# A change to a kernel

A Trainium2 kernel in Tile for eight cores. Each change is traced through the code before it is run; then its result is given, and at the end why.

## The inputs

From the reference program:

~~~python
kernel_name = 'mk_seq_postln_d2_jaxref_r8_20d063'
~~~

The reference program's inputs, by name, type and shape, before any split over the cores:

~~~text
L0_attn_x: bfloat16 [1, 2048, 256]
L0_attn_Wq: bfloat16 [256, 256]
L0_attn_bq: bfloat16 [256]
L0_attn_Wk: bfloat16 [64, 256]
L0_attn_bk: bfloat16 [64]
L0_attn_Wv: bfloat16 [64, 256]
L0_attn_bv: bfloat16 [64]
L0_attn_Wo: bfloat16 [256, 256]
L0_attn_bo: bfloat16 [256]
L0_ffn_gate_w: bfloat16 [256, 768]
L0_ffn_up_w: bfloat16 [256, 768]
L0_ffn_down_w: bfloat16 [768, 256]
L0_ffn_gate_scale: bfloat16 [768]
L0_ffn_up_scale: bfloat16 [768]
L0_ffn_down_scale: bfloat16 [256]
L1_attn_wq: bfloat16 [256, 256]
L1_attn_wk: bfloat16 [256, 256]
L1_attn_wv: bfloat16 [256, 256]
L1_attn_wo: bfloat16 [256, 256]
L1_ffn_w_gate: bfloat16 [1024, 256]
L1_ffn_w_up: bfloat16 [1024, 256]
L1_ffn_w_down: bfloat16 [256, 1024]
~~~

## The kernel

This version passes the check below. Parts that the changes do not touch are left out, as marked.

~~~python
import numpy as np
import ml_dtypes
import concourse.bass as bass
from concourse import mybir
ALL = ("core_a", "core_b", "hbm")
ACT = mybir.ActivationFunctionType
OP = mybir.AluOpType
BF = mybir.dt.bfloat16
F32 = mybir.dt.float32
GROUPS = [list(range(8))]
SHIFT0 = 59.0
BUDGET = 768
FILL = 768
BIG = 1e30
DMAX = 1e34
def input_shard_spec():
    return {
        "L0_ffn_gate_w": (None, ALL),
        "L0_ffn_up_w": (None, ALL),
        "L0_ffn_down_w": (ALL, None),
        "L0_ffn_gate_scale": (ALL,),
        "L0_ffn_up_scale": (ALL,),
        "L1_attn_wq": (ALL, None),
        "L1_attn_wk": (ALL, None),
        "L1_attn_wv": (ALL, None),
        "L1_ffn_w_gate": (ALL, None),
        "L1_ffn_w_up": (ALL, None),
        "L1_ffn_w_down": (None, ALL),
    }
def _constants():
    ident = np.eye(128, dtype=np.float32)
# ... lines 32 to 55 left out
    for c in range(8):
        pos = 8 * np.arange(256) + c
        ang = pos[None, :] * np.repeat(inv, 2)[:, None]
        cos, sin = np.cos(ang), np.sin(ang)
        per[c, :, 0:256] = np.tile(np.concatenate([cos, sin], 0), (4, 1))
        per[c, :, 256:512] = np.tile(cos, (8, 1))
        per[c, :, 512:768] = np.tile(sin, (8, 1))
        key = 8 * np.arange(16)[None, :] + np.arange(8)[:, None]
        for p in range(128):
            k = p % 32
            if k < 16:
                per[c, p, 768:896] = np.where(key > 8 * k + c, -BIG, 0.0).reshape(128)
    sel = np.zeros((16, 16, 128), np.float32)
    for h in range(16):
        sel[h, h] = -1.0
    mx = np.zeros((8, 128, 576), np.float32)
    for i in range(4):
        mx[:, 32 * i : 32 * i + 16, 16 * i : 16 * i + 16] = np.eye(16)
        mx[:, 32 * i + 16, 0 : 16 * i] = 1.0
        mx[:, 32 * i : 32 * i + 16, 64 + 128 * i : 192 + 128 * i] = per[:, 0:16, 768:896]
        mx[:, 32 * i + 16, 64 + 128 * i : 192 + 128 * i] = -BIG
    bf = ml_dtypes.bfloat16
    return cst.astype(bf), per.astype(bf), msk, sel.astype(bf), mx.astype(bf)
def _units(p):
    full = [(j, 64) for j in range(4 * p)]
    d = [(4 * p + i, 64 - 16 * i) for i in range(4)]
    if p == 0:
        return [[d[0], d[3]], [d[1], d[2]]]
    us = [full[i : i + 2] for i in range(0, len(full) - 4, 2)]
    return us + [[f, g] for f, g in zip(full[-4:], (d[2], d[1], d[3], d[0]))]
def kernel(tc, ins, outs):
# ... lines 87 to 91 left out
    sel_d = nc.inline_tensor(sel_np, name="sel")
# ... lines 93 to 95 left out
    with ExitStack() as es:
        cp = es.enter_context(tc.sbuf_pool(name="cp", bufs=1))
        wp = es.enter_context(tc.sbuf_pool(name="wp", bufs=3))
        pp = es.enter_context(tc.sbuf_pool(name="pp", bufs=6))
        ps = es.enter_context(tc.psum_pool(name="ps", bufs=3))
        po = es.enter_context(tc.psum_pool(name="po", bufs=1))
        pm = es.enter_context(tc.psum_pool(name="pm", bufs=1))
        KT0 = [cp.tile([128, 8, 128], BF, name=f"KT0_{h}") for h in range(2)]
        VA0 = [cp.tile([128, 8, 68], BF, name=f"VA0_{h}") for h in range(2)]
        W0 = cp.tile([128, 8, 640], BF, name="W0")
        A1 = cp.tile([128, 8, 192], BF, name="A1")
        G1 = cp.tile([128, 8, 768], BF, name="G1")
        CH = [(0, 0, 128), (1, 0, 128)]
        KT1 = [cp.tile([128, 8, 2, n], BF, name=f"KT1_{c}") for c, (_, _, n) in enumerate(CH)]
        VA1 = [cp.tile([128, n // 16, 272], BF, name=f"VA1_{c}") for c, (_, _, n) in enumerate(CH)]
        OU = [cp.tile([128, 8, 256], BF, name=f"ou_{h}") for h in range(2)]
        FL = cp.tile([1, 8, 16], BF, name="FL")
        KT1x = [cp.tile([128, 8, 2, n], BF, name=f"KT1x_{c}") for c, (_, _, n) in enumerate(CH)]
        VA1x = [cp.tile([128, n // 16, 272], BF, name=f"VA1x_{c}") for c, (_, _, n) in enumerate(CH)]
        OUx = [cp.tile([128, 8, 256], BF, name=f"oux_{h}") for h in range(2)]
# ... lines 116 to 122 left out
        nsem = [0]
        def send(dst, src, pat="R p f -> S p R f", **kw):
            k = nsem[0]
            nsem[0] += 1
            i = cc.remote_dma_broadcast_einops(dst, src, remote_sem=cc.sems[k], repeat=pat, **kw)
            cc.wait_inc(cc.sems[k], i, acquire=[dst])
        xo = cp.tile([128, 2, 256], BF, name="xo")
        xv = ins["L0_attn_x"][0].rearrange("(h i c) f -> c i h f", h=2, c=8)
        cst = cp.tile([128, 832], BF, name="cst_sb")
        wkv = cp.tile([64, 2, 256], BF, name="wkv")
        per = cp.tile([128, 896], BF, name="per_sb")
        wq = cp.tile([128, 2, 256], BF, name="wq")
        bk = cp.tile([64, 1], BF, name="bk")
        bq = cp.tile([128, 2], BF, name="bq")
        brow = cp.tile([1, 320], BF, name="brow")
        wo0 = cp.tile([128, 2, 256], BF, name="wo0")
        f0 = cp.tile([128, 640], BF, name="f0")
        srow = cp.tile([1, 448], BF, name="srow")
        a1 = cp.tile([128, 256], BF, name="a1")
        wo1 = cp.tile([128, 2, 256], BF, name="wo1")
        g1 = cp.tile([128, 2, 256], BF, name="g1")
        d1 = cp.tile([128, 2, 128], BF, name="d1")
        msk = cp.tile([128, 2], F32, name="msk_sb")
        v0 = cp.tile([128, 2, 4, 17], BF, name="v0")
        v1 = [cp.tile([128, 16, 17], BF, name=f"v1_{h}") for h in range(2)]
        ones = cp.tile([1, 128], BF, name="ones")
# ... lines 149 to 165 left out
        def later(**kw):
            d = nc.sync.dma_start(**kw)
            tc.add_manual_dep(
                d.ins, last.ins.name, mybir.DependencyInfo(mybir.DependencyClass.NoSync, mybir.DependencyReason.DATA), reason="loads needed first"
            )
# ... lines 171 to 192 left out
        pro.enter_context(tc.manual_schedule())
        ident = cst[:, 0:128]
        pk = cst[0:64, 128:256]
        pq = cst[:, 256:768]
# ... lines 197 to 199 left out
        mhalf = cp.tile([128, 1], F32, name="mhalf")
        nc.gpsimd.memset(mhalf[:], -0.5)
        O = po.tile([128, 512], F32, name="O")
        nc.vector.memset(O[:], 0.0)
        cols = [0]
        def mm(out, **kw):
            r = kw["rhs"].shape
            n = 1
            for d in r[1:]:
                n *= d
            cols[0] += n
            nc.tensor.matmul(out, **kw)
        def tr(out, in_, idn):
            cols[0] += in_.shape[0]
            nc.tensor.transpose(out, in_, idn)
        def s_tile(nm):
            return ps.tile([128, 2, 512], F32, name=nm, tag="S")
        def m_tile(nm, shape=(128, 512), dt=F32):
            return pm.tile(list(shape), dt, name=nm, tag="M")
        wqT = cp.tile([128, 2, 8, 128], BF, name="wqT")
        def wq_prep(ch):
            wqp = s_tile("wqp")
            for kt in range(2):
                nc.tensor.matmul(wqp[:, kt, :], lhsT=wq[:, kt, 128 * ch : 128 * ch + 128], rhs=pq, start=True, stop=True)
            for kt in range(2):
                nc.scalar.copy(wqT[:, ch, :, 64 * kt : 64 * kt + 64], wqp[:, kt, :].rearrange("p (a b) -> p a b", a=8))
# ... lines 226 to 231 left out
        wkvT = cp.tile([128, 384], BF, name="wkvT")
# ... lines 233 to 238 left out
        xT = cp.tile([128, 2, 256], BF, name="xT")
# ... lines 240 to 242 left out
        bvk = cp.tile([128, 65], F32, name="bvk")
        nc.vector.tensor_copy(bvk[:], wt[:, 1, 0:65])
        kp = s_tile("kp")
        K0 = cp.tile([128, 256], BF, name="K0")
# ... lines 247 to 262 left out
        fA = cp.tile([128, 640], BF, name="fA")
        fB = cp.tile([128, 640], F32, name="fB")
        fa_ = cp.tile([128, 640], BF, name="fabs")
        fQ = cp.tile([128, 640], F32, name="fQ")
        fW = cp.tile([128, 640], BF, name="fW")
        fS = cp.tile([128, 448], F32, name="fS")
# ... lines 269 to 286 left out
        Qr = cp.tile([128, 4, 256], BF, name="Qr")
        def q_rope(q0, n, q_ps):
# ... lines 289 to 308 left out
            for qp, rs_ in q_ps:
                m = len(rs_)
                qa = wp.tile([128, 2, 256], BF, name="qa")
# ... lines 312 to 320 left out
        KJ0 = [cp.tile([128, 8, 8, 16], BF, name=f"KJ0_{h}") for h in range(2)]
        def kj0(h):
            nc.vector.tensor_copy(KJ0[h][:], KT0[h][:].rearrange("p r (j i) -> p j r i", j=8))
# ... lines 324 to 328 left out
        woT0 = cp.tile([128, 2, 256], BF, name="woT0")
        woT1 = cp.tile([128, 2, 256], BF, name="woT1")
        xb = cp.tile([128, 2, 256], F32, name="xb")
        A1c = cp.tile([128, 2, 3, 256], BF, name="A1c")
        def prep_q(p):
            if p == 2:
                kj0(1)
                yield 0.0, True, None
            for rs_ in (range(0, 2), range(2, 4)):
                q_rope(64 * p, 64, [(m_tile("qsb")[:, 0:256], rs_)])
                yield 0.9, True, 0.8
        def prep():
            f0_scale()
            yield 0.0, True, 0.8
            wo0p = cp.tile([128, 2, 2, 128], BF, name="wo0p")
# ... lines 344 to 359 left out
            a1T = cp.tile([128, 192], BF, name="a1T")
# ... lines 361 to 363 left out
        def prep_g():
            g1p = m_tile("g1p", (128, 6, 128), BF)
            for w in range(2):
                for ch in range(2):
                    tr(g1p[:, 2 * w + ch, :], g1[:, w, 128 * ch : 128 * ch + 128], ident)
            for oc in range(2):
                tr(g1p[:, 4 + oc, :], d1[:, oc, :], ident)
            g1T = cp.tile([128, 768], BF, name="g1T")
            nc.vector.tensor_copy(g1T[:, 0:512], g1p[:, 0:4].rearrange("p a b -> p (a b)"))
            nc.vector.tensor_scalar(g1T[:, 512:768], g1p[:, 4:6].rearrange("p a b -> p (a b)"), 0.5, None, op0=OP.mult)
            send(G1[:], g1T[:])
            yield 0.0, True, 1.6
        def prep_a():
            for ch in range(2):
                nc.vector.tensor_copy(
                    A1c[:, ch].rearrange("p w (r f) -> p w r f", r=8),
                    A1[:].rearrange("p r (k w f) -> p k w r f", k=2, w=3)[:, ch],
                )
                yield 0.9, False, None
        def prep_late():
            wop1 = m_tile("wop1", (128, 2, 256), BF)
            for oc in range(2):
                for sp in range(2):
                    tr(wop1[:, sp, 128 * oc : 128 * oc + 128], wo1[:, oc, 128 * sp : 128 * sp + 128], ident)
            nc.vector.tensor_copy(woT1[:], wop1[:])
            yield 0.0, True, 1.0
        class Bg:
            def __init__(self):
                self.t, self.mfree, self.lock, self.gens = 0.0, 0.0, None, []
            def add(self, gen, delay=0.0, need=True):
                self.gens.append([gen, self.t + delay, need])
                return gen
            def step(self, e):
                try:
                    d, need, m = next(e[0])
                except StopIteration:
                    self.gens.remove(e)
                    if self.lock is e[0]:
                        self.lock = None
                    return
                e[1], e[2] = self.t + d, need
                if m == "hold":
                    self.lock = e[0]
                else:
                    if self.lock is e[0]:
                        self.lock = None
                    if m is not None:
                        self.mfree = self.t + m
            def slot(self, budget):
                c0 = cols[0]
                while cols[0] - c0 < budget:
                    for e in self.gens:
                        free = True if self.lock is e[0] else self.lock is None and self.t >= self.mfree
                        if self.t >= e[1] - 1e-6 and (free or not e[2]):
                            break
                    else:
                        break
                    self.step(e)
                return cols[0] - c0
            def drain_lock(self):
                self.step(next(e for e in self.gens if e[0] is self.lock))
            def drain(self, gen):
                while any(e[0] is gen for e in self.gens):
                    e = next((e for e in self.gens if self.lock is e[0]), None)
                    if e is None:
                        e = next(e for e in self.gens if e[0] is gen)
                    self.step(e)
        bg = Bg()
        KJ1 = [cp.tile([128, 2, n // 16, 8, 16], BF, name=f"KJ1_{c}") for c, (_, _, n) in enumerate(CH)]
        Qp = [cp.tile([128, 2, 2, 64], BF, name=f"Qp_{p}") for p in range(4)]
        kloc = lambda j: (j // 8, j % 8)
        def qk(layer, p, segs, mT=None):
            Ss = [s_tile("S") for _ in range(2)]
# ... lines 437 to 461 left out
            for j, n in segs:
                if j >= 4 * p:
                    for u in range(2):
                        for i in range(2):
                            g = 2 * u + i
                            pr = slice(32 * g, 32 * g + 32)
                            nc.tensor.matmul(
                                Ss[u][:, i, 4 * off : 4 * off + 4 * n].rearrange("p (r q) -> p r q", r=4)[:, :, 0:16],
                                lhsT=amask[pr, :], rhs=b0[pr, :].rearrange("p (r q) -> p r q", r=4),
                                start=False, stop=True, skip_group_check=True,
                            )
                off += n
            if mT is not None:
                off = 0
                for j, n in segs:
                    for h in range(16):
                        g, b = h // 4, 4 * off + (h % 4) * n
                        nc.tensor.matmul(
                            Ss[g // 2][:, g % 2, b : b + n], lhsT=sel[:, h, :], rhs=mT[:, 64 - n : 64],
                            start=False, stop=True, skip_group_check=True,
                        )
                    off += n
            return Ss, 4 * off
        def ex(S, w, shift):
            P = pp.tile([128, 2, 512], BF, name="P")
            nc.scalar.activation(P[:, :, 0:w], S[:, :, 0:w], ACT.Exp, bias=shift, scale=0.25)
            return P
        def pv(layer, p, segs, Ps, VA1=VA1):
            hf = 256 * (p % 2)
            off = 0
            for j, n in segs:
                if layer == 0:
                    for g in range(4):
                        nc.tensor.matmul(
                            O[32 * g : 32 * g + 17, hf : hf + 256].rearrange("p (r q) -> p r q", r=4)[:, :, 64 - n : 64],
                            lhsT=VA0[j // 8][:, j % 8, 17 * g : 17 * g + 17],
                            rhs=Ps[g // 2][:, g % 2, 4 * off : 4 * off + 4 * n].rearrange("p (r q) -> p r q", r=4),
                            start=j == 0, stop=True, skip_group_check=True,
                        )
                else:
                    c, jj = kloc(j)
                    for s in range(4):
                        for a in range(4):
                            hd = 8 * (s // 2) + 2 * a + s % 2
                            b = 4 * off + s * n
                            nc.tensor.matmul(
                                O[32 * a : 32 * a + 17, hf + 64 * s + 64 - n : hf + 64 * s + 64],
                                lhsT=VA1[c][:, jj, 17 * hd : 17 * hd + 17],
                                rhs=Ps[a // 2][:, a % 2, b : b + n],
                                start=j == 0 and s == 0, stop=True, skip_group_check=True,
                            )
                off += n
        onec = cp.tile([128, 16], BF, name="onec")
        nc.gpsimd.memset(onec[:], 1.0)
        zeros = cp.tile([128, 128], BF, name="zeros")
        nc.gpsimd.memset(zeros[:], 0.0)
        def warm(p, n):
            h = 256 * (p % 2)
            while n > 0:
                m = min(n, 256)
                nc.tensor.matmul(O[:, h : h + m], lhsT=zeros[:], rhs=cst[:, 0:m], start=False, stop=True, skip_group_check=True)
                n -= m
        def warm_s(k):
            t = s_tile("W")
            for i in range(k):
                nc.tensor.matmul(t[:, i % 2, :], lhsT=zeros[:], rhs=cst[:, 0:512], start=True, stop=True)
        pend = []
        def flush():
            while pend:
                pend.pop(0)()
        crit = [False]
        def attention(layer, p, after):
            us = _units(p)
            def slot():
                if crit[0]:
                    warm(p if k > 1 else p - 1, 512)
                    return
                n = bg.slot(BUDGET)
                if n < FILL and (layer, p) not in ((0, 0), (0, 1)):
                    warm(p if k > 1 else p - 1, FILL - n)
            for k, segs in enumerate(us):
                Ss, w = qk(layer, p, segs)
                dt = (2 * w * 0.833 + 50) / 1000
                slot()
                Ps = [ex(Ss[0], w, -SHIFT0 if layer == 0 else 0.0)]
                bg.t += dt
                flush()
                yield dt
                slot()
                Ps.append(ex(Ss[1], w, -SHIFT0 if layer == 0 else 0.0))
                bg.t += dt
                pend.append(lambda segs=segs, Ps=Ps: pv(layer, p, segs, Ps))
                yield dt
            pend.append(after)
        gm = cp.tile([128, 8, 8], F32, name="gm")
        def finalize(p, layer=None):
            hf = 256 * (p % 2)
            Ot = wp.tile([128, 8, 32], F32, name="Ot")
            nc.vector.transpose(Ot[:].rearrange("p a b -> p (a b)"), O[:, hf : hf + 256])
            rc = wp.tile([128, 8], F32, name="rc")
            nc.vector.reciprocal(rc[:], Ot[:, :, 16])
            at = wp.tile([128, 2, 2, 2, 16], BF, name="at")
            Ov = Ot[:].rearrange("p (sp s2 qb) w -> p s2 sp qb w", sp=2, s2=2)
            rv = rc[:].rearrange("p (sp s2 qb) -> p s2 sp qb", sp=2, s2=2)
            for s2 in range(2):
                nc.vector.tensor_tensor(
                    at[:, :, :, s2, :], Ov[:, s2, :, :, 0:16],
                    rv[:, s2].unsqueeze(3).to_broadcast([128, 2, 2, 16]), op=OP.mult,
                )
            aT = wp.tile([128, 2, 64], BF, name="aT", bufs=4)
            nc.vector.transpose(aT[:].rearrange("p a b -> p (a b)"), at[:].rearrange("p a b c d -> p (a b c d)"))
            if layer is not None:
                nc.vector.scalar_tensor_tensor(gm[:, 4 * layer + p, :], rc[:], 100.0, Ot[:, :, 16], op0=OP.mult, op1=OP.max)
            return aT
        I32 = mybir.dt.int32
        def ln(y_ps, pr, res):
            if res is None:
                y = y_ps
            else:
                y = wp.tile([128, 256], F32, name="y")
                nc.vector.tensor_tensor(y[pr], y_ps[pr, 0:256], res, op=OP.add)
            st = wp.tile([128, 6], F32, name="st")
            nc.vector.bn_stats(st[pr], y[pr, 0:256])
            mv = wp.tile([128, 2], F32, name="mv")
            nc.vector.bn_aggr(mv[pr], st[pr])
            rs = wp.tile([128, 1], F32, name="rs")
            ve = wp.tile([128, 1], F32, name="ve")
            nc.vector.tensor_scalar(ve[pr], mv[pr, 1:2], 1e-5, None, op0=OP.add)
            nc.gpsimd.tensor_tensor(rs[pr], ve[pr], mhalf[pr], op=OP.pow)
            xn = wp.tile([128, 256], BF, name="xn", bufs=12)
            nc.vector.tensor_scalar(xn[pr], y[pr, 0:256], mv[pr, 0:1], rs[pr], op0=OP.subtract, op1=OP.mult)
            return xn
        def residual(y_ps, xt, pr):
            for ch in range(2):
                mm(
                    y_ps[pr, 128 * ch : 128 * ch + 128], lhsT=xt[:, ch, 0 : pr.stop - pr.start], rhs=ident,
                    start=ch == 0, stop=False, skip_group_check=True,
                )
        def transp(xn, pr, nr):
            tp = m_tile("tp", (128, 2, 128), BF)
            for ch in range(2):
                tr(tp[:, ch, 0:nr], xn[pr, 128 * ch : 128 * ch + 128], ident[pr, pr])
            xt = wp.tile([128, 2, 128], BF, name="xt", bufs=10)
            nc.vector.tensor_copy(xt[:, :, 0:nr], tp[:, :, 0:nr])
            return xt
        def ffn(xn, xt, pr, nr, W, M, goff, uoff, doff, wide, out):
            rc = 256 // nr
            hh = wp.tile([128, 8, 128], BF, name="hh")
            for k in range(8 // rc):
                def half(dst, off):
                    for R in range(rc):
                        for ch in range(2):
                            mm(
                                dst[:, nr * R : nr * R + nr],
                                lhsT=W[:, rc * k + R, off + ch * M : off + ch * M + M], rhs=xt[:, ch, 0:nr],
                                start=ch == 0, stop=ch == 1,
                            )
                gu = wp.tile([128, 256], F32, name="gu")
                th = wp.tile([128, 256], F32, name="th")
                hv = hh[0:M, rc * k : rc * k + rc, 0:nr]
                if wide:
                    Gt = s_tile("G")
                    gate, up = Gt[0:M, 0, 0:256], Gt[0:M, 1, 0:256]
                    half(up, uoff)
                    half(gate, goff)
                    nc.scalar.copy(gu[0:M], up)
                    nc.scalar.activation(th[0:M], gate, ACT.Tanh, scale=0.5)
                    nc.vector.tensor_tensor(gu[0:M], gu[0:M], gate, op=OP.mult)
                else:
                    gs = wp.tile([128, 256], F32, name="gs")
                    for dst, off in ((gs, goff), (gu, uoff)):
                        Gt = m_tile("G")
                        half(Gt[0:M, 0:256], off)
                        nc.vector.tensor_copy(dst[0:M], Gt[0:M, 0:256])
                        if dst is gs:
                            yield 0.1, True, 0.6
                    nc.scalar.activation(th[0:M], gs[0:M], ACT.Tanh, scale=0.5)
                    nc.vector.tensor_tensor(gu[0:M], gu[0:M], gs[0:M], op=OP.mult)
                nc.vector.scalar_tensor_tensor(
                    hv, th[0:M].rearrange("p (r q) -> p r q", r=rc), 1.0,
                    gu[0:M].rearrange("p (r q) -> p r q", r=rc), op0=OP.add, op1=OP.mult,
                )
                if not wide:
                    yield 0.1, True, 0.6
            y_ps = m_tile("yd_ps")
            if wide:
                residual(y_ps, xt, pr)
            for R in range(8):
                mm(
                    y_ps[pr, 0:256], lhsT=hh[0:M, R, 0:nr], rhs=W[0:M, R, doff : doff + 256],
                    start=R == 0 and not wide, stop=R == 7, skip_group_check=True,
                )
                if R in (1, 4) and not wide:
                    yield 0.1, True, "hold"
            out.append(ln(y_ps, pr, None if wide else xn[pr]))
            yield 2.4, True, 0.9
        def wo_ln(aTs, woT, xt, res, pr, bias=None):
            y_ps = m_tile("y_ps")
            if xt is not None:
                residual(y_ps, xt, pr)
                if bias is not None:
                    mm(y_ps[pr, 0:256], lhsT=ones[:, pr], rhs=bias, start=False, stop=False, skip_group_check=True)
            for p, aT in aTs:
                b = 64 * (p % 2)
                for sp in range(2):
                    mm(
                        y_ps[b : b + 64, 0:256], lhsT=aT[:, sp, :], rhs=woT[:, sp, :],
                        start=sp == 0 and xt is None, stop=sp == 1, skip_group_check=True,
                    )
            return ln(y_ps, pr, None if xt is not None else res)
        X2 = [None] * 2
        pieces = [[0, 1], [2, 3]]
        CH1 = [(0, 0, 128), (1, 0, 64), (1, 64, 64)]
        pieces1 = [[0, 1], [2], [3]]
        aTs = {}
        def chain0(c, KT1=KT1, VA1=VA1):
            h, r0, nr = CH[c]
            pr = slice(r0, r0 + nr)
            fast = c == 1
            x1 = wo_ln(
                [(p, aTs[0, p]) for p in pieces[c]], woT0, xT[:, :, 128 * h : 128 * h + 128] if fast else None,
                xb[pr, h, :], pr, brow[:, 64:320] if fast else None,
            )
            yield 2.4, True, 0.9
            xt = transp(x1, pr, nr)
            yield (0.0 if fast else 0.9), True, 0.8
            o = []
            yield from ffn(x1, xt, pr, nr, W0, 96, 0, 192, 384, fast, o)
            X2[c] = (o[0], xt := transp(o[0], pr, nr))
            yield (0.0 if fast else 0.9), True, 0.8
            J = m_tile("J")
            def proj(w):
                for T in range(2):
                    for ch in range(2):
                        b = (2 * w + T) * nr
                        mm(
                            J[:, b : b + nr], lhsT=A1c[:, ch, w, 128 * T : 128 * T + 128], rhs=xt[:, ch, 0:nr],
                            start=ch == 0, stop=ch == 1,
                        )
            proj(1)
            k1 = wp.tile([128, 256], BF, name="k1")
            nc.vector.tensor_copy(k1[:, 0 : 2 * nr], J[:, 2 * nr : 4 * nr])
            send(KT1[c][:].rearrange("p r t i -> p r (t i)"), k1[:, 0 : 2 * nr])
            if not fast:
                yield 0.8, True, "hold"
            Jv = s_tile("Jv") if fast else None
            if fast:
                for ch in range(2):
                    mm(Jv[pr, 0, 0:256], lhsT=xt[:, ch, 0:nr], rhs=A1c[:, ch, 2, :], start=ch == 0, stop=ch == 1)
                nc.scalar.copy(v1[h][pr, :, 0:16], Jv[pr, 0, 0:256].rearrange("p (a b) -> p a b", a=16))
                send(VA1[c][:], v1[h][pr].rearrange("p g d -> p (g d)"), "R (j i) f -> S (R i) j f", sizes={"j": nr // 16, "i": 16})
            proj(0)
            for p in pieces[c]:
                b = 64 * (p % 2) - r0
                for e in range(2):
                    nc.vector.tensor_scalar(
                        Qp[p][:, :, e, :], J[:, 0 : 2 * nr].rearrange("p (a b) -> p a b", a=2)[:, :, b : b + 64],
                        msk[:, e : e + 1], None, op0=OP.mult,
                    )
            if not fast:
                yield 0.1, True, 1.6
                Jv = m_tile("Jv")
                for ch in range(2):
                    mm(Jv[pr, 0:256], lhsT=xt[:, ch, 0:nr], rhs=A1c[:, ch, 2, :], start=ch == 0, stop=ch == 1)
                nc.vector.tensor_copy(v1[h][pr, :, 0:16], Jv[pr, 0:256].rearrange("p (a b) -> p a b", a=16))
                send(VA1[c][:], v1[h][pr].rearrange("p g d -> p (g d)"), "R (j i) f -> S (R i) j f", sizes={"j": nr // 16, "i": 16})
            yield 3.5, False, 0.8
            for T in range(2):
                nc.vector.tensor_copy(KJ1[c][:, T], KT1[c][:, :, T].rearrange("p r (j i) -> p j r i", i=16))
            yield 0.5, False, None
        ov = outs[0][0].rearrange("(h i c) f -> h i (c f)", h=2, c=8)
        def chain1(c, OU=OU):
            h, r0, nr = CH1[c]
            pr = slice(r0, r0 + nr)
            fast = c == 2
            x3 = wo_ln([(p, aTs[1, p]) for p in pieces1[c]], woT1, X2[h][1][:, :, r0 : r0 + nr] if fast else None, X2[h][0][pr], pr)
            if fast:
                warm_s(5)
                if OU is not OUx:
                    check_range()
            yield 2.4, True, 0.9
            xt = transp(x3, pr, nr)
            yield (0.0 if fast else 0.9), True, 0.8
            o = []
            yield from ffn(x3, xt, pr, nr, G1, 128, 0, 256, 512, fast, o)
            x4 = o[0]
            send(OU[h][pr], x4[pr])
            if fast and OU is not OUx:
                nc.vector.tensor_reduce(flag[:], FL[:], axis=mybir.AxisListType.XY, op=OP.max)
            yield 3.0, False, None
            nc.sync.dma_start(out=ov[h][pr], in_=OU[h][pr].rearrange("p r f -> p (r f)"))
            yield 0.0, False, None
        flag = cp.tile([1, 1], I32, name="flag")
        def check_range():
            g1_ = wp.tile([128, 1], F32, name="g1_")
            nc.vector.tensor_reduce(g1_[:], gm[:], axis=mybir.AxisListType.XY, op=OP.max)
            gb = wp.tile([128, 1], BF, name="gb")
            nc.vector.tensor_scalar(gb[:], g1_[:], DMAX, None, op0=OP.is_gt)
            fp = m_tile("fp")
            nc.tensor.matmul(fp[0:1, 0:16], lhsT=gb[:], rhs=onec[:], start=True, stop=True)
            fs = wp.tile([1, 16], BF, name="fs")
            nc.vector.tensor_scalar(fs[:], fp[0:1, 0:16], 1.0, None, op0=OP.min)
            send(FL[:], fs[:])
        def done(layer, p):
            aTs[layer, p] = finalize(p, layer)
            for c, ps_ in enumerate(pieces1 if layer else pieces):
                if ps_[-1] == p:
                    if (layer, c) == (0, 0):
                        bg.drain(pg[0])
                    g = (chain1 if layer else chain0)(c)
                    gens[layer, c] = g
                    if (layer, c) not in ((0, 1), (1, 2)):
                        bg.add(g, 1.7)
                    if (layer, c) == (0, 0):
                        bg.add(prep_a(), 6.0, False)
                        bg.add(prep_g(), 9.0)
                        bg.add(prep_late(), 13.0)
        gens = {}
        pg = []
        def run(layer, p):
            return attention(layer, p, lambda: done(layer, p))
        def full(g):
            for _ in g:
                pass
        full(run(0, 0))
        pq_ = bg.add(prep_q(2))
        pg.append(bg.add(prep()))
        full(run(0, 1))
        bg.drain(pq_)
        pq_ = bg.add(prep_q(3))
        full(run(0, 2))
        bg.drain(pq_)
        full(run(0, 3))
        def early():
            yield from run(1, 0)
            yield from run(1, 1)
        for e in list(bg.gens):
            bg.drain(e[0])
        flush()
        crit[0] = True
        att = early()
        credit = 1.5
        for d, _, _ in gens[0, 1]:
            credit += d
            while credit > 0.4:
                dt = next(att, None)
                if dt is None:
                    break
                credit -= dt
        full(att)
        crit[0] = False
        full(run(1, 2))
        full(run(1, 3))
        flush()
        warm_s(3)
        bg.drain(gens[1, 0])
        bg.drain(gens[1, 1])
        full(gens[1, 2])
        pro.close()
        unsafe = nc.values_load(flag[0:1, 0:1], min_val=0, max_val=1)
        sel = cp.tile([16, 16, 128], BF, name="sel_sb")
        mxm = cp.tile([128, 576], BF, name="mxm")
        with tc.If(unsafe != 0, preferred_fallthrough_block=False):
            nc.sync.dma_start(out=sel[:], in_=sel_d[:, :, :])
            nc.sync.dma_start(out=mxm[:], in_=mx_d[bass.ds(pid, 1)].squeeze(0))
            def row_max(layer, p):
                mx = wp.tile([64, 4, 16], F32, name="mx")
                for k in range(p + 1):
                    for hp in range(8):
                        S = s_tile("Sx")
                        for e in range(2):
                            h = 2 * hp + e
                            g, r = h // 4, h % 4
                            pr = slice(32 * g, 32 * g + 32)
                            if layer == 0:
                                lq = Qr[pr, r, 64 * p : 64 * p + 64]
                                rk = KJ0[k // 2][pr, 4 * (k % 2) : 4 * (k % 2) + 4]
                            else:
                                lq = Qp[p][pr, r // 2, r % 2, :]
                                rk = KJ1[k // 2][pr, r // 2, 4 * (k % 2) : 4 * (k % 2) + 4]
                            nc.tensor.matmul(S[0:64, e, :], lhsT=lq, rhs=rk.rearrange("p j r i -> p (j r i)"), start=True, stop=k < p, skip_group_check=True)
                            if k == p:
                                nc.tensor.matmul(S[0:64, e, :], lhsT=mxm[:, 0:64], rhs=mxm[:, 64:576], start=False, stop=True, skip_group_check=True)
                        nc.vector.tensor_reduce(mx[:, k, 2 * hp : 2 * hp + 2], S[0:64, :, :], axis=mybir.AxisListType.X, op=OP.max)
                mb = wp.tile([64, 16], BF, name="mb")
                nc.vector.tensor_reduce(mb[:], mx[:, 0 : p + 1].rearrange("p k h -> p h k"), axis=mybir.AxisListType.X, op=OP.max)
                mp = m_tile("mp", (16, 64), BF)
                nc.tensor.transpose(mp[:], mb[:], ident[0:64, 0:64])
                mT = wp.tile([16, 64], BF, name="mT")
                nc.vector.tensor_copy(mT[:], mp[:])
                return mT
            for layer in range(2):
                for p in range(4):
                    mT = row_max(layer, p)
                    for segs in _units(p):
                        Ss, w = qk(layer, p, segs, mT)
                        pv(layer, p, segs, [ex(S, w, 0.0) for S in Ss], VA1x)
                    aTs[layer, p] = finalize(p)
                    for c, ps_ in enumerate(pieces1 if layer else pieces):
                        if ps_[-1] == p:
                            full(chain1(c, OUx) if layer else chain0(c, KT1x, VA1x))
~~~

## The check

Each version is built for the chip and then run in the instruction-level simulator with its race detector on. The run must end, and the outputs must be finite and agree with the reference within bounds. A version can fail by a data race, a semaphore race, a deadlock, NaN or inf, wrong values, a read of memory that it has not written, or a refusal by the build. The simulator fills memory that was never written with NaN and refuses most reads of bytes that still belong to an earlier tile. Tile gives a tile its slot at its first write; tiles of one tag take their slots in the order in which the code first writes them, while other ready work may be reordered; a deadlock over slots is found when the kernel is built.

## Change 1, to the kernel above

~~~diff
--- before.py
+++ after.py
@@ -11,8 +11,10 @@
 SHIFT0 = 59.0
 BUDGET = 768
 FILL = 768
+MF = 1.2
+W1, W2, C0, W3 = 4, 0, -0.5, 0
 BIG = 1e30
-DMAX = 1e34
+DMIN, DMAX = 1e-32, 1e34
 def input_shard_spec():
     return {
         "L0_ffn_gate_w": (None, ALL),
@@ -65,9 +67,10 @@
             k = p % 32
             if k < 16:
                 per[c, p, 768:896] = np.where(key > 8 * k + c, -BIG, 0.0).reshape(128)
-    sel = np.zeros((16, 16, 128), np.float32)
+    sel = np.zeros((4, 32, 16, 128), np.float32)
     for h in range(16):
-        sel[h, h] = -1.0
+        sel[:, h, h] = -1.0
+    sel = sel.reshape(128, 16, 128)
     mx = np.zeros((8, 128, 576), np.float32)
     for i in range(4):
         mx[:, 32 * i : 32 * i + 16, 16 * i : 16 * i + 16] = np.eye(16)
@@ -200,7 +203,11 @@
         mhalf = cp.tile([128, 1], F32, name="mhalf")
         nc.gpsimd.memset(mhalf[:], -0.5)
         O = po.tile([128, 512], F32, name="O")
-        nc.vector.memset(O[:], 0.0)
+        tiny = cp.tile([1, 128], BF, name="tiny")
+        nc.vector.memset(tiny[:], 1e-36)
+        cst1 = cp.tile([1, 512], BF, name="cst1")
+        nc.vector.memset(cst1[:], 1.0)
+        nc.tensor.matmul(O[:], lhsT=tiny[:], rhs=cst1[:], start=True, stop=True, skip_group_check=True)
         cols = [0]
         def mm(out, **kw):
             r = kw["rhs"].shape
@@ -477,7 +484,8 @@
                     for h in range(16):
                         g, b = h // 4, 4 * off + (h % 4) * n
                         nc.tensor.matmul(
-                            Ss[g // 2][:, g % 2, b : b + n], lhsT=sel[:, h, :], rhs=mT[:, 64 - n : 64],
+                            Ss[g // 2][:, g % 2, b : b + n], lhsT=sel[32 * g : 32 * g + 32, h, :],
+                            rhs=mT[32 * g : 32 * g + 32, 64 - n : 64],
                             start=False, stop=True, skip_group_check=True,
                         )
                     off += n
@@ -486,6 +494,7 @@
             P = pp.tile([128, 2, 512], BF, name="P")
             nc.scalar.activation(P[:, :, 0:w], S[:, :, 0:w], ACT.Exp, bias=shift, scale=0.25)
             return P
+        exact = [False]
         def pv(layer, p, segs, Ps, VA1=VA1):
             hf = 256 * (p % 2)
             off = 0
@@ -496,7 +505,7 @@
                             O[32 * g : 32 * g + 17, hf : hf + 256].rearrange("p (r q) -> p r q", r=4)[:, :, 64 - n : 64],
                             lhsT=VA0[j // 8][:, j % 8, 17 * g : 17 * g + 17],
                             rhs=Ps[g // 2][:, g % 2, 4 * off : 4 * off + 4 * n].rearrange("p (r q) -> p r q", r=4),
-                            start=j == 0, stop=True, skip_group_check=True,
+                            start=j == 0 and (p > 1 or exact[0]), stop=True, skip_group_check=True,
                         )
                 else:
                     c, jj = kloc(j)
@@ -532,11 +541,14 @@
         crit = [False]
         def attention(layer, p, after):
             us = _units(p)
+            owed = [0]
             def slot():
                 if crit[0]:
-                    warm(p if k > 1 else p - 1, 512)
+                    warm(p if k > 1 else p - 1, 512 - owed.pop())
+                    owed.append(0)
                     return
-                n = bg.slot(BUDGET)
+                n = bg.slot(BUDGET) + owed.pop()
+                owed.append(0)
                 if n < FILL and (layer, p) not in ((0, 0), (0, 1)):
                     warm(p if k > 1 else p - 1, FILL - n)
             for k, segs in enumerate(us):
@@ -546,6 +558,10 @@
                 Ps = [ex(Ss[0], w, -SHIFT0 if layer == 0 else 0.0)]
                 bg.t += dt
                 flush()
+                if k == min(4, len(us) - 1) and (layer, p) not in ((0, 0), (0, 1)):
+                    h = 256 * (p % 2)
+                    nc.tensor.matmul(O[:, h : h + 256], lhsT=tiny[:], rhs=cst1[:, 0:256], start=False, stop=True, skip_group_check=True)
+                    owed[0] = 256
                 yield dt
                 slot()
                 Ps.append(ex(Ss[1], w, -SHIFT0 if layer == 0 else 0.0))
@@ -571,10 +587,10 @@
             aT = wp.tile([128, 2, 64], BF, name="aT", bufs=4)
             nc.vector.transpose(aT[:].rearrange("p a b -> p (a b)"), at[:].rearrange("p a b c d -> p (a b c d)"))
             if layer is not None:
-                nc.vector.scalar_tensor_tensor(gm[:, 4 * layer + p, :], rc[:], 100.0, Ot[:, :, 16], op0=OP.mult, op1=OP.max)
+                nc.vector.scalar_tensor_tensor(gm[:, 4 * layer + p, :], rc[:], DMIN * DMAX, Ot[:, :, 16], op0=OP.mult, op1=OP.max)
             return aT
         I32 = mybir.dt.int32
-        def ln(y_ps, pr, res):
+        def ln(y_ps, pr, res, out):
             if res is None:
                 y = y_ps
             else:
@@ -589,8 +605,11 @@
             nc.vector.tensor_scalar(ve[pr], mv[pr, 1:2], 1e-5, None, op0=OP.add)
             nc.gpsimd.tensor_tensor(rs[pr], ve[pr], mhalf[pr], op=OP.pow)
             xn = wp.tile([128, 256], BF, name="xn", bufs=12)
+            if res is None or late[0]:
+                yield 1.5, True, 0.9
             nc.vector.tensor_scalar(xn[pr], y[pr, 0:256], mv[pr, 0:1], rs[pr], op0=OP.subtract, op1=OP.mult)
-            return xn
+            out.append(xn)
+            yield (0.8 if res is None else 2.4), True, (None if res is None else 0.9)
         def residual(y_ps, xt, pr):
             for ch in range(2):
                 mm(
@@ -598,7 +617,7 @@
                     start=ch == 0, stop=False, skip_group_check=True,
                 )
         def transp(xn, pr, nr):
-            tp = m_tile("tp", (128, 2, 128), BF)
+            tp = ps.tile([128, 2, 1024], BF, name="tp", tag="S") if late[0] else m_tile("tp", (128, 2, 128), BF)
             for ch in range(2):
                 tr(tp[:, ch, 0:nr], xn[pr, 128 * ch : 128 * ch + 128], ident[pr, pr])
             xt = wp.tile([128, 2, 128], BF, name="xt", bufs=10)
@@ -607,6 +626,7 @@
         def ffn(xn, xt, pr, nr, W, M, goff, uoff, doff, wide, out):
             rc = 256 // nr
             hh = wp.tile([128, 8, 128], BF, name="hh")
+            post = None
             for k in range(8 // rc):
                 def half(dst, off):
                     for R in range(rc):
@@ -618,7 +638,16 @@
                             )
                 gu = wp.tile([128, 256], F32, name="gu")
                 th = wp.tile([128, 256], F32, name="th")
+                gs = None if wide else wp.tile([128, 512], F32, name="gs")
                 hv = hh[0:M, rc * k : rc * k + rc, 0:nr]
+                def tail(gu=gu, th=th, gs=gs, hv=hv):
+                    if not wide:
+                        nc.scalar.activation(th[0:M], gs[0:M, 0:256], ACT.Tanh, scale=0.5)
+                        nc.vector.tensor_tensor(gu[0:M], gs[0:M, 256:512], gs[0:M, 0:256], op=OP.mult)
+                    nc.vector.scalar_tensor_tensor(
+                        hv, th[0:M].rearrange("p (r q) -> p r q", r=rc), 1.0,
+                        gu[0:M].rearrange("p (r q) -> p r q", r=rc), op0=OP.add, op1=OP.mult,
+                    )
                 if wide:
                     Gt = s_tile("G")
                     gate, up = Gt[0:M, 0, 0:256], Gt[0:M, 1, 0:256]
@@ -627,22 +656,21 @@
                     nc.scalar.copy(gu[0:M], up)
                     nc.scalar.activation(th[0:M], gate, ACT.Tanh, scale=0.5)
                     nc.vector.tensor_tensor(gu[0:M], gu[0:M], gate, op=OP.mult)
+                    tail()
                 else:
-                    gs = wp.tile([128, 256], F32, name="gs")
-                    for dst, off in ((gs, goff), (gu, uoff)):
-                        Gt = m_tile("G")
-                        half(Gt[0:M, 0:256], off)
-                        nc.vector.tensor_copy(dst[0:M], Gt[0:M, 0:256])
-                        if dst is gs:
-                            yield 0.1, True, 0.6
-                    nc.scalar.activation(th[0:M], gs[0:M], ACT.Tanh, scale=0.5)
-                    nc.vector.tensor_tensor(gu[0:M], gu[0:M], gs[0:M], op=OP.mult)
-                nc.vector.scalar_tensor_tensor(
-                    hv, th[0:M].rearrange("p (r q) -> p r q", r=rc), 1.0,
-                    gu[0:M].rearrange("p (r q) -> p r q", r=rc), op0=OP.add, op1=OP.mult,
-                )
-                if not wide:
-                    yield 0.1, True, 0.6
+                    Gt = m_tile("G")
+                    half(Gt[0:M, 0:256], goff)
+                    if post is not None:
+                        post()
+                    half(Gt[0:M, 256:512], uoff)
+                    nc.vector.tensor_copy(gs[0:M], Gt[0:M, :])
+                    post = tail
+                    yield 0.1, True, MF
+            if post is not None:
+                post()
+                yield 0.5, True, None
+            if late[0] and wide:
+                yield 0.0, True, None
             y_ps = m_tile("yd_ps")
             if wide:
                 residual(y_ps, xt, pr)
@@ -653,10 +681,12 @@
                 )
                 if R in (1, 4) and not wide:
                     yield 0.1, True, "hold"
-            out.append(ln(y_ps, pr, None if wide else xn[pr]))
-            yield 2.4, True, 0.9
-        def wo_ln(aTs, woT, xt, res, pr, bias=None):
-            y_ps = m_tile("y_ps")
+            if late[0] and not wide:
+                late[0] = "ln"
+                yield 0.3, True, "hold"
+            yield from ln(y_ps, pr, None if wide else xn[pr], out)
+        def wo_ln(aTs, woT, xt, res, pr, out, bias=None):
+            y_ps = m_tile("y_ps") if xt is None else s_tile("y_ps")[:, 0, :]
             if xt is not None:
                 residual(y_ps, xt, pr)
                 if bias is not None:
@@ -668,24 +698,26 @@
                         y_ps[b : b + 64, 0:256], lhsT=aT[:, sp, :], rhs=woT[:, sp, :],
                         start=sp == 0 and xt is None, stop=sp == 1, skip_group_check=True,
                     )
-            return ln(y_ps, pr, None if xt is not None else res)
+            yield from ln(y_ps, pr, None if xt is not None else res, out)
         X2 = [None] * 2
         pieces = [[0, 1], [2, 3]]
         CH1 = [(0, 0, 128), (1, 0, 64), (1, 64, 64)]
         pieces1 = [[0, 1], [2], [3]]
         aTs = {}
+        at_copy = [False]
+        late = [False]
         def chain0(c, KT1=KT1, VA1=VA1):
             h, r0, nr = CH[c]
             pr = slice(r0, r0 + nr)
             fast = c == 1
-            x1 = wo_ln(
+            o = []
+            yield from wo_ln(
                 [(p, aTs[0, p]) for p in pieces[c]], woT0, xT[:, :, 128 * h : 128 * h + 128] if fast else None,
-                xb[pr, h, :], pr, brow[:, 64:320] if fast else None,
+                xb[pr, h, :], pr, o, brow[:, 64:320] if fast else None,
             )
-            yield 2.4, True, 0.9
+            x1 = o.pop()
             xt = transp(x1, pr, nr)
             yield (0.0 if fast else 0.9), True, 0.8
-            o = []
             yield from ffn(x1, xt, pr, nr, W0, 96, 0, 192, 384, fast, o)
             X2[c] = (o[0], xt := transp(o[0], pr, nr))
             yield (0.0 if fast else 0.9), True, 0.8
@@ -725,6 +757,7 @@
                     mm(Jv[pr, 0:256], lhsT=xt[:, ch, 0:nr], rhs=A1c[:, ch, 2, :], start=ch == 0, stop=ch == 1)
                 nc.vector.tensor_copy(v1[h][pr, :, 0:16], Jv[pr, 0:256].rearrange("p (a b) -> p a b", a=16))
                 send(VA1[c][:], v1[h][pr].rearrange("p g d -> p (g d)"), "R (j i) f -> S (R i) j f", sizes={"j": nr // 16, "i": 16})
+            at_copy[0] = True
             yield 3.5, False, 0.8
             for T in range(2):
                 nc.vector.tensor_copy(KJ1[c][:, T], KT1[c][:, :, T].rearrange("p r (j i) -> p j r i", i=16))
@@ -734,15 +767,14 @@
             h, r0, nr = CH1[c]
             pr = slice(r0, r0 + nr)
             fast = c == 2
-            x3 = wo_ln([(p, aTs[1, p]) for p in pieces1[c]], woT1, X2[h][1][:, :, r0 : r0 + nr] if fast else None, X2[h][0][pr], pr)
-            if fast:
-                warm_s(5)
-                if OU is not OUx:
-                    check_range()
-            yield 2.4, True, 0.9
+            o = []
+            yield from wo_ln([(p, aTs[1, p]) for p in pieces1[c]], woT1, X2[h][1][:, :, r0 : r0 + nr] if fast else None, X2[h][0][pr], pr, o)
+            x3 = o.pop()
+            rng = check_range() if fast and OU is not OUx else iter((0, 0))
+            next(rng)
             xt = transp(x3, pr, nr)
+            next(rng)
             yield (0.0 if fast else 0.9), True, 0.8
-            o = []
             yield from ffn(x3, xt, pr, nr, G1, 128, 0, 256, 512, fast, o)
             x4 = o[0]
             send(OU[h][pr], x4[pr])
@@ -753,15 +785,17 @@
             yield 0.0, False, None
         flag = cp.tile([1, 1], I32, name="flag")
         def check_range():
-            g1_ = wp.tile([128, 1], F32, name="g1_")
-            nc.vector.tensor_reduce(g1_[:], gm[:], axis=mybir.AxisListType.XY, op=OP.max)
+            ext = wp.tile([128, 1], F32, name="ext")
+            nc.vector.tensor_reduce(ext[:], gm[:], axis=mybir.AxisListType.XY, op=OP.max)
             gb = wp.tile([128, 1], BF, name="gb")
-            nc.vector.tensor_scalar(gb[:], g1_[:], DMAX, None, op0=OP.is_gt)
-            fp = m_tile("fp")
+            nc.vector.tensor_scalar(gb[:], ext[:], DMAX, None, op0=OP.is_gt)
+            yield
+            fp = s_tile("fp")[:, 0, :]
             nc.tensor.matmul(fp[0:1, 0:16], lhsT=gb[:], rhs=onec[:], start=True, stop=True)
             fs = wp.tile([1, 16], BF, name="fs")
             nc.vector.tensor_scalar(fs[:], fp[0:1, 0:16], 1.0, None, op0=OP.min)
             send(FL[:], fs[:])
+            yield
         def done(layer, p):
             aTs[layer, p] = finalize(p, layer)
             for c, ps_ in enumerate(pieces1 if layer else pieces):
@@ -795,13 +829,23 @@
         def early():
             yield from run(1, 0)
             yield from run(1, 1)
-        for e in list(bg.gens):
-            bg.drain(e[0])
         flush()
+        warm_s(W1)
+        next(gens[0, 1])
+        while bg.gens and not (len(bg.gens) == 1 and bg.gens[0][0] is gens[0, 0] and at_copy[0]):
+            e = next((e for e in bg.gens if bg.lock is e[0]), None)
+            bg.step(e or next(e for e in bg.gens if not (e[0] is gens[0, 0] and at_copy[0])))
+        warm_s(W2)
+        next(gens[0, 1])
         crit[0] = True
         att = early()
-        credit = 1.5
+        credit = C0
+        first = True
         for d, _, _ in gens[0, 1]:
+            if first:
+                bg.drain(gens[0, 0])
+                first = False
+                continue
             credit += d
             while credit > 0.4:
                 dt = next(att, None)
@@ -813,13 +857,24 @@
         full(run(1, 2))
         full(run(1, 3))
         flush()
-        warm_s(3)
+        late[0] = True
         bg.drain(gens[1, 0])
-        bg.drain(gens[1, 1])
-        full(gens[1, 2])
+        c1, c2 = gens[1, 1], gens[1, 2]
+        next(c2)
+        while late[0] is True and next(c1, None) is not None:
+            pass
+        warm_s(W3)
+        next(c2)
+        next(c2)
+        next(c1, None)
+        next(c2)
+        next(c1, None)
+        next(c1, None)
+        full(c2)
+        full(c1)
         pro.close()
         unsafe = nc.values_load(flag[0:1, 0:1], min_val=0, max_val=1)
-        sel = cp.tile([16, 16, 128], BF, name="sel_sb")
+        sel = cp.tile([128, 16, 128], BF, name="sel_sb")
         mxm = cp.tile([128, 576], BF, name="mxm")
         with tc.If(unsafe != 0, preferred_fallthrough_block=False):
             nc.sync.dma_start(out=sel[:], in_=sel_d[:, :, :])
@@ -843,13 +898,16 @@
                             if k == p:
                                 nc.tensor.matmul(S[0:64, e, :], lhsT=mxm[:, 0:64], rhs=mxm[:, 64:576], start=False, stop=True, skip_group_check=True)
                         nc.vector.tensor_reduce(mx[:, k, 2 * hp : 2 * hp + 2], S[0:64, :, :], axis=mybir.AxisListType.X, op=OP.max)
-                mb = wp.tile([64, 16], BF, name="mb")
-                nc.vector.tensor_reduce(mb[:], mx[:, 0 : p + 1].rearrange("p k h -> p h k"), axis=mybir.AxisListType.X, op=OP.max)
-                mp = m_tile("mp", (16, 64), BF)
-                nc.tensor.transpose(mp[:], mb[:], ident[0:64, 0:64])
-                mT = wp.tile([16, 64], BF, name="mT")
+                mb = wp.tile([64, 4, 2, 16], BF, name="mb")
+                nc.vector.memset(mb[:], 0.0)
+                nc.vector.tensor_reduce(mb[:, 0, 0, :], mx[:, 0 : p + 1].rearrange("p k h -> p h k"), axis=mybir.AxisListType.X, op=OP.max)
+                nc.vector.tensor_copy(mb[:, 1:4, 0, :], mb[:, 0:1, 0, :].to_broadcast([64, 3, 16]))
+                mp = m_tile("mp", (128, 64), BF)
+                nc.tensor.transpose(mp[:], mb[:].rearrange("p a b c -> p (a b c)"), ident[0:64, 0:64])
+                mT = wp.tile([128, 64], BF, name="mT")
                 nc.vector.tensor_copy(mT[:], mp[:])
                 return mT
+            exact[0] = True
             for layer in range(2):
                 for p in range(4):
                     mT = row_max(layer, p)
~~~

### Trace

1. Hunks in order.
- Constants MF, W1, W2, C0, W3, DMIN; `sel` becomes [128,16,128], four copies at 32-partition steps.
- O loses its `memset` and gets a K=1 matmul of `tiny` (1e-36) by `cst1`, `start=True`.
- The max-subtraction matmuls read `sel`/`mT` at partitions 32g.
- Layer-0 `pv` starts a group only for p > 1 or `exact`.
- `attention` adds one `tiny` matmul per pass and an `owed` count.
- `ln` and `wo_ln` become generators; fast `y_ps`, late `tp` and `fp` move to tag S.
- Narrow `ffn` uses one 512-column M tile per k, with a deferred `tail`.
- chain0, chain1 and `check_range` follow the new generators.
- The driver reorders `gens[0,1]`, then c1 and c2.
- The exact path gets a 128-row `mT`.

2. Does O hold written, correct data without the memset? `tiny` [1,128] and `cst1` [1,512] are set by VectorE just above. The matmul covers 128 partitions × 512 fp32, one whole bank, with start, so every bit is set and every element is 1e-36, a normal number in bf16 and fp32. Layer 0, p=0 and p=1 then add, with nothing clearing bits in between, because start is false for both. At p=2, j=0 starts and clears the bank's bits in each quadrant; half 1 belongs to p=1. `flush` ran p=1's last pv and its finalize at k=0, and p=2's first pv is flushed at k=1. So no unread sum loses a bit.

3. Can the added `tiny` matmul land before the group's start? `_units` gives 2, 4, 6, 8 units; `k == min(4, len(us) - 1)` is 1, 3, 4, 4. It follows `flush()`, which at k=1 has run unit 0. j=0 is in unit 0 every time (d0 for p=0, full[0] otherwise) with n=64, hence all 256 columns. The start precedes it, and PE writes land in issue order. In layer 1 the start is at j==0, s==0 per quadrant a; s=1..3 find clear bits and overwrite. The amount added is 1e-36. Rows 17 to 31 are not used by finalize's output. `DMIN * DMAX` is still 100; a zero sum gives 1e36·100 = 1e38, finite and above DMAX.

4. Is a K=1 matmul into a bank that K=128 matmuls write a row-tile problem? The Trainium skill warns about different row tiles in one bank. The unchanged bias matmul `lhsT=ones[:, pr]`, K=1, goes between K=128 matmuls into one y_ps. The new matmul starts at partition 0 as that one does, and a full-height matmul shares row group 0 with it, so the two are not disjoint row tiles.

5. `owed`: pop then append keeps one element; `owed[0] = 256` is consumed at the next slot. Under crit, 512−256 leaves 256. Warm adds zeros, or overwrites a finalized half.

6. Narrow ffn, nr=128, M=96, rc=2, k=0..3. Gate goes to columns 0:256, up to 256:512 of one bank. Each (ch0 start, ch1 add) group finishes before the next start, and cleared bits leave data alone. The copy reads all 512 before the yield, so M is free there. Tail k−1 runs during k, before the copy that first writes k's gs: an ffn has one live gs, of three slots. th and gu are first written in the tail, with default arguments binding the right tiles. After k=3, `post()` writes the last hv before any R matmul reads hh. At nr=64, rc=4, two trips go the same way. The wide form calls tail with gs=None and skips the narrow lines.

7. Does a yield inside `ln` strand an M or S tile? With res None, y is PSUM and is read again after the yield. chain0(1) call 1: y_ps is in tag S. The bg steps that follow (chain0(0), prep_a, prep_g, prep_late) take only M. Its mv and rs stay live; chain0(0) makes at most two more ln calls, against three slots. Call 2 writes xn and frees y_ps. Call 3 does the transpose, then `gens[0, 0]` is drained, which writes KJ1[0] before `att` first runs. Call 4 does four G tiles, then yd_ps in M, and yields. Only `att` runs then; it takes S and O, since under crit slot() calls warm only. done(1,0) starts no chain. Call 5 reads yd_ps; call 6 is the next M writer. No cycle.

8. Does the new loop before crit terminate and pick a valid entry? `flush()` runs done(0,3) first, so gens[0,1] exists. The lock holder is preferred; at_copy is set just before a non-hold yield. If gens[0,0] is alone after that, the loop ends; otherwise another entry exists for `next`. Qp[0], Qp[1] and KT1[0] are issued by then, and A1c by prep_a.

9. The late phase. c2 step 1: y_ps in S, paused. c1 runs until it sets `late[0] = "ln"` with its M y_ps complete but unread. c2 steps 2 and 3 use S for tp and fp, not M. c1 then reads y_ps into SBUF y and frees M. c2 step 4 does two G tiles and yields; c1 writes xn, then sends OU; `full(c2)` first writes yd_ps with M free.

10. Could c1 be elsewhere? If it passed R=7 before late was set, the while loop exhausts it and each `next(c1, None)` is harmless. The bad case is gens[1,0] setting "ln" itself, leaving c1 able to hold M across c2's yd_ps. From done(1,1), about 22 µs of bg time remain (9.5 for p=2, 13.2 for p=3, less 0.9). chain1(0) takes wo near 2, transpose near 5, four G steps to about 11.5, and R=7 near 16. It passes while late is False. If c1 holds the lock during a drain, it is stepped to its ln yield, which also frees M.

11. tp in S is [128,2,1024] bf16, 4096 bytes, two banks like every S tile; ch=1 starts at byte 2048. PSUM stays 6+1+1 banks. `check_range` runs after done(1,3), so all eight gm blocks are written; each send has its own semaphore and the order is the same on all cores.

12. `warm_s(0)` makes a tile that is never written, so it takes no slot.

13. Exact path: mb columns are 32a+16b+h, so mT row 32g+h holds head h; rows 16 to 31 are memset zero. The transpose is [64,128] to [128,64] bf16. `sel` keeps 4096 bytes per partition. Each g keeps its own bank. SBUF grows by some 4 KiB (gs 3 KiB, cst1 1 KiB); the total is not summed here.

14. Left out: `_constants`, `f0_scale`, `prep`, `q_rope` in part. No printed step fails. The riskiest new access is PSUM y_ps read after ln's yield; the S tag for wo_ln and `next(c1, None)` before `full(c2)` close it. A pass is expected, with residual doubt on slot order and SBUF space.

Verdict before the run: it passes the check (chance of passing: 77 in 100).

### Result

The version passed the check.

## Why change 1 passed

A near version deadlocked:

~~~text
concourse.bass_interp.DeadlockException: Deadlock detected!
Tile tp_2821 (needed by I-2822, InstMatmult from kernel.py::221) is waiting for a slot of tag 'M' of pool 'pm' (bufs=1); all of that tag's slots are held by yd_ps_2806.
If the tiles on a line above must be live at the same time, raise bufs= for their tag or give some of them another tag.
Core 0, ins I-2823, InstMatmult from kernel.py::221 deadlocked waiting for instruction I-2822, InstMatmult from kernel.py::221 to start in instruction I-2823
Core 0, ins I-2825, InstTensorCopy from kernel.py::624 deadlocked waiting for instruction I-2823, InstMatmult from kernel.py::221 to complete in instruction I-2825
[cut]
~~~

From that version to this one:

~~~diff
--- before.py
+++ after.py
@@ -618,5 +618,5 @@
                 )
         def transp(xn, pr, nr):
-            tp = m_tile("tp", (128, 2, 128), BF)
+            tp = ps.tile([128, 2, 1024], BF, name="tp", tag="S") if late[0] else m_tile("tp", (128, 2, 128), BF)
             for ch in range(2):
                 tr(tp[:, ch, 0:nr], xn[pr, 128 * ch : 128 * ch + 128], ident[pr, pr])
~~~

The near version broke at the single slot of tag M (`pm`, `bufs=1`) in the closing phase. The driver steps c1 until `late[0] = "ln"`. By then c1's narrow `yd_ps = m_tile("yd_ps")` is fully written, but it is paused before `ln`, so nothing has read it. The driver then calls `next(c2)` twice: the first writes `xn`, and the second runs `transp(x3, pr, nr)`. Only the following `next(c1, None)` issues the `tensor_tensor` that reads c1's tile into `y`.

In the near version that transpose took tag M. Its message says `tp_2821` waits for tag 'M', whose slots are held by `yd_ps_2806`, and that the `InstTensorCopy` waits on the transposes. Line 624 is the copy in `transp`, and the numbers fit c2's `tp` and c1's `yd_ps`: the fourteen from 2807 to 2820 are the eight R matmuls, the unwritten tile of `warm_s(0)`, the write of `xn`, and the two tiles and two VectorE instructions that open `check_range`. The releasing read comes later in code order, under `tc.manual_schedule()`, so it would sit behind that copy on VectorE.

The passing line gives `tp` `tag="S"` `if late[0]`; the string "ln" is truthy, so it applies here. `fp` uses S too, so c2 writes no M tile until `yd_ps` in `full(c2)`, after c1's read. That `yd_ps` held the only slot comes from the message, and the order of its reader from the code.

On a chip. No chip run of this version is shown, and a pass in the simulator leaves that open.

The trace in hindsight. The forecast was right. Step 9 decided it: c1's y_ps is "complete but unread" while c2 steps 2 and 3 use S for `tp` and `fp`, and S for `tp` is exactly what the near version lacked (`fp` was in S there too). No step that decides the result is false. Step 1's "one `tiny` matmul per pass" leaves out that passes 0 and 1 of layer 0 get none. Step 14 gave the top risk to PSUM y_ps being read after the yield in `ln`, rather than to `tp`, though step 9 had covered it. The result settles the open doubts on slot order and SBUF space. Step 10's µs timings are estimates, but its 22 µs recounts: 9.56 for p=2 plus 13.17 for p=3, less 0.90. Step 13's 4 KiB of growth leaves out `tiny` (256 bytes) and the wider `mb` (three slots, 224 bytes more each), so it is nearer 5 KiB. The exact path of step 13 has no printed run that shows it was taken.

To carry over. When generators sharing a one-slot PSUM tag are interleaved by hand, list for each pause which tile is written but not yet read for the last time, and check that no other generator writes that tag before the step that issues that last read.
